# A change to a kernel

A Trainium2 kernel in raw Bass. Each change is traced through the code before it is run; then its result is given, and at the end why.

## The inputs

From the reference program:

~~~python
kernel_name = 'mk_cond_resid_d4_seqx_r4_10edf6'
~~~

The reference program's inputs, by name, type and shape:

~~~text
x: float32 [32, 64, 512]
itok_Bx257_0_4111: int32 [32, 257]
itok_B_37_3939: int32 [32]
itok_B_0_7: int32 [32]
itok_B_0_3: int32 [32]
itok_B_0_6: int32 [32]
L0_cond_Wq: float32 [512, 512]
L0_cond_Wk: float32 [256, 512]
L0_cond_Wv: float32 [256, 512]
L0_cond_Wo: float32 [512, 512]
L0_cond_q_norm_scale: float32 [64]
L0_cond_k_norm_scale: float32 [64]
L0_cond_k_blocks: float32 [4112, 4, 16, 64]
L0_cond_v_blocks: float32 [4112, 4, 16, 64]
L1_cond_weights: float32 [8, 64, 64]
L2_cond_W_base: float32 [512, 512]
L2_cond_Wt: float32 [512, 512]
L2_cond_A: float32 [4, 16, 512]
L2_cond_B_w: float32 [4, 512, 16]
L2_cond_Wp: float32 [512, 512]
L2_cond_scaling: float32 [4]
L3_cond_W: float32 [512, 512]
L3_cond_A: float32 [8, 16, 512]
L3_cond_Bm: float32 [8, 512, 16]
L3_cond_scalings: float32 [8]
~~~

## The kernel

This version passes the check below. Parts that the changes do not touch are left out, as marked.

~~~python
import concourse.bass as bass
from concourse import mybir
from contextlib import ExitStack
import numpy as np
NB, NT, D = 32, 64, 512
G, HD = 4, 64
BLOCK, WINDOW, NSLOT = 16, 256, 257
NPOOL = 16 * NSLOT
TILES = NB // 2
C = D // 128
WS = 21
NW = 5
# ... lines 13 to 15 left out
KP = WK // CH
SP_ = KP // BLOCK
NE2, NE3, RANK = 4, 8, 16
STAGES = 3
WINDOWS = 5
# ... lines 21 to 25 left out
_WIDTHS = [[("ident", 128), ("same_batch", 128), ("of3", NE3)],
# ... lines 27 to 33 left out
def constants():
# ... lines 35 to 43 left out
    put("same_batch", (p[:, None] // 64 == p[None, :] // 64))
    put("of3", (p[:, None] // RANK == np.arange(NE3)[None, :]))
# ... lines 46 to 60 left out
def build(nc, xt, xtok, kvrows, wkv, wq, wo, qs, ks, w1, wbn, wt, a2t, b2t, wpt, s2, w3, a3t, b3t, s3,
          table, kvl, subj, ad2, ad3, const, constf, conste, masks, out):
    f32, i32, f16, f32r = mybir.dt.float32, mybir.dt.int32, mybir.dt.float16, mybir.dt.float32r
    ALU, ACT, AX = mybir.AluOpType, mybir.ActivationFunctionType, mybir.AxisListType.X
    ctx = ExitStack()
    with ctx:
        def sb(name, shape, dt=f32):
            return ctx.enter_context(nc.sbuf_tensor(name, shape, dt))
        def sem(name):
# ... lines 70 to 77 stand in the diff
        cst = [sb("cst", [128, NCONST[0]]), sb("cst_few", [NB, NCONST[1]]), sb("cst_first", [128, NCONST[2]])]
        def con(name, rows=128):
            k, c, w = CONST[name]
            return cst[k][0:rows, c:c + w]
        ident = con("ident")
        wq_s = [sb(f"wq_{w}", [128, C, 512], f32r) for w in ("hi", "lo")]
        wo_s = [sb(f"wo_{w}", [128, C, 512], f32r) for w in ("hi", "lo")]
        wf_s = [sb(f"wf_{w}", [128, C, 512], f32r) for w in ("hi", "lo")]
        t2tab = sb("t2tab", [128, NE2, C, 2, RANK], f32r)
        t3tab = sb("t3tab", [128, NE3, C, 2, RANK], f32r)
# ... lines 88 to 95 left out
        same = part(NB, NW * WX * NB // 2, f16).rearrange("p (j n) -> p j n", j=NW)
# ... lines 97 to 125 left out
        half = sb("half", [128, 8])
        xt_s = [sb(f"xt_s{i}", [128, C, 128]) for i in range(4)]
        xq_s = [sb(f"xq_{w}", [128, C, 128], f32r) for w in ("hi", "lo")]
        sq, t1, t2 = sb("sq", [128, 8, 64]), sb("t1", [128, 8, 64]), sb("t2", [128, 8, 64])
        ss, ms = sb("ss", [128, 8]), sb("ms", [128, 8])
        rstd = [sb(f"rstd{i}", [128, 8]) for i in range(2)]
        qrot = sb("qrot", [128, 512])
        qt_s = [sb(f"qt_s{i}", [128, 512]) for i in range(2)]
        negmax = sb("negmax", [128, G])
        psum_p = [sb(f"psum_p{i}", [128, G]) for i in range(2)]
# ... lines 136 to 145 stand in the diff
        upt = sb("upt", [128, C, 2, 64])
        ct = sb("ct", [128, 64])
        wpt_late = sb("wpt_late", [128, C * 512])
        wpt_s = wpt_late[:].rearrange("p (c n) -> p c n", c=C)
        ctm = wpt_late[:, 0:512].rearrange("p (e r) -> p e r", e=NE3)
        u2f = wpt_late[:, 512:1024]
        u2c = [low2[:], upt[:].rearrange("p c a r -> p (c a r)"), a3_s[:].rearrange("p c r -> p (c r)"), wpt_late[:, 1536:2048]]
        kv_s.append(wpt_late[0:KP, 0:CH * 512].rearrange("p (c n) -> p c n", c=CH))
# ... lines 154 to 159 stand in the diff
        sinx = early("sinx", [128, TILES, 32])
        nsinx = early("nsinx", [128, TILES, 32])
        cosx = early("cosx", [128, TILES, 32])
        wkv_s = early("wkv_s", [128, C, 512])
        kvo = [early(f"kvo{i}", [128, 2, 512]) for i in range(2)]
# ... lines 165 to 182 stand in the diff
        tb = bank[4:6]
        ob = bank[6]
        gb = bank[7]
        names = """l_first l_const l_few l_kvc l_kv l_ad l_scale l_table l_wbn l_w3 l_low l_wt l_wpt l_low3 l_w1tab
            set_dve zeroed row0_stored slot_ready blk_ready blkd_ready blkrow_mm blkrow_ev covered same_ready later_ready
# ... lines 188 to 197 stand in the diff
        l_xt = [sem(f"l_xt{i}") for i in range(4)]
        l_mask = [sem(f"l_mask{i}") for i in range(3)]
        l_w1 = [sem(f"l_w1{i}") for i in range(2)]
        l_sel = [sem(f"l_sel{i}") for i in range(2)]
        kv_stored = [sem(f"kv_stored{i}") for i in range(2)]
        stored = [sem(f"stored{i}") for i in range(2)]
# ... lines 204 to 207 left out
        HW = WX * NB // 2
        HR = WIN_COLS // 2
        def x_count(t):
            return 1 if t == 0 else 4 + t // 4 + (1 if t % 4 else 0)
        def table_half(eng, w, a):
            lo, hi = (nscale[w][:, 32 * h:32 * h + 32].unsqueeze(1).to_broadcast([128, TILES, 32]) for h in (0, 1))
            if a == 0:
                eng.tensor_tensor(costab[w][:, :, 0:32], cosx[:], lo, ALU.mult)
                return eng.tensor_tensor(costab[w][:, :, 32:64], cosx[:], hi, ALU.mult)
            eng.tensor_tensor(sintab[w][:, :, 32:64], sinx[:], lo, ALU.mult)
            return eng.tensor_tensor(sintab[w][:, :, 0:32], nsinx[:], hi, ALU.mult)
        def qb(t):
            return gb if t == 0 else sbk[3]
# ... lines 221 to 223 left out
        def _(sp):
# ... lines 225 to 232 left out
            def load_split(k):
                after(sp, S["split_lo"], k - STAGES + 1)
                sp.dma_start(stage[k % STAGES][:], splits[k][2]).then_inc(l_stage[k % STAGES], 16)
# ... lines 236 to 274 left out
            load_rows(wbn_s, wbn, "l_wbn")
            store_pair(5)
            spread_rows()
            sp.dma_start(b3_s[:], b3t).then_inc(S["l_low3"], 16)
            store_pair(6)
            load_rows(w3_s, w3, "l_w3")
# ... lines 281 to 289 left out
            def load_mask(b):
                after(sp, S["negs_ready"], 4 * (b - 2))
                o = sp.value_load(offi[0:1, b:b + 1], min_val=0, max_val=SHIFT)
                sp.dma_start(mask[b % 3][:], masks[:, bass.ds(o, WK)]).then_inc(l_mask[b % 3], 16)
            def load_tile(t):
                i = t % 2
                after(sp, S["l1_mm"], t - 1)
                for u in range(2):
                    s = sp.value_load(subj_s[0:1, 2 * t + u:2 * t + u + 1], min_val=0, max_val=7)
# ... lines 299 to 305 stand in the diff
                    a3 = sp.value_load(ad3_s[0:1, 2 * t + u:2 * t + u + 1], min_val=0, max_val=NE3 - 1)
                    a23 = sp.value_load(pair_s[0:1, 2 * t + u:2 * t + u + 1], min_val=0, max_val=NE2 * NE3 - 1)
                    for l, tab, a in ((0, ttab2, a2), (1, ttab3, a3)):
# ... lines 309 to 319 stand in the diff
                sp.wait_ge(kv_stored[i], 32 * (PAIRS // 2))
            for b in range(3):
                load_mask(b)
            load_x(2)
            load_x(3)
            load_split(6)
            load_split(7)
            sp.wait_ge(S["w1_ident"], 1)
            sp.dma_start(wtab.rearrange("s c d -> c s d"), w1tab[:]).then_inc(S["u_stored"], 16)
            sp.wait_ge(S["t2_ev"], 1)
# ... lines 330 to 350 stand in the diff
                    sp.dma_start(xtok_s[:], xtok[t]).then_inc(S["l_xtok"], 16)
            store_out(TILES - 2)
            store_out(TILES - 1)
            for i in range(2):
                sp.wait_ge(stored[i], 8 * TILES)
        @block.gpsimd
        def _(pool):
            P = nc.gpsimd
            P.memset(half[:], -0.5)
# ... lines 360 to 366 left out
            for i in range(2):
                P.indirect_dma_start(blk_i[i][:], None, table, bass.IndirectOffsetOnAxis(ap=slots[:, i:i + 1], axis=0),
# ... lines 369 to 374 left out
            P.tensor_tensor(blkd.rearrange("p (s b) -> p s b", b=NB), blk[:].unsqueeze(2).to_broadcast([NB, WX, NB]),
                            con("ident", NB)[:, 0:NB].unsqueeze(1).to_broadcast([NB, WX, NB]), ALU.mult).then_inc(S["blkd_ready"], 1)
            def root(w, value, i):
                pool.wait_ge(S[w + "_ms"], value)
                P.tensor_tensor(rstd[i][:], ms[:], half[:], ALU.pow).then_inc(S[w + "_rstd"], 1)
            def split_low(k):
                pool.wait_ge(S["split_hi"], k + 1)
                P.tensor_tensor(splits[k][1], stage[k % STAGES][:], splits[k][0].bitcast(f32), ALU.subtract).then_inc(S["split_lo"], 1)
# ... lines 383 to 390 left out
            for j in range(NW - 2, NW):
                last = P.tensor_scalar(same[:, j, :], blkrow, blk[:, WS + j:WS + j + 1], None, ALU.is_equal)
            last.then_inc(S["same_ready"], 1)
# ... lines 394 to 400 left out
            def gather(b, new):
                i = b % WINDOWS
                if new:
                    pool.wait_ge(kv_in[i], 96 * (b // WINDOWS) + 48)
                for c in range(CH):
                    P.indirect_dma_start(
                        kv_s[i][:, c, :], None, newkv if new else kvrows,
                        bass.IndirectOffsetOnAxis(ap=idx_all[:, new * CH + c, b:b + 1], axis=0),
                        bounds_check=NB * NT if new else NPOOL * BLOCK - 1, oob_is_err=False,
                    ).then_inc(kv_in[i], 16)
# ... lines 411 to 413 left out
            gather(0, 0)
            root("k", 8, 0)
            gather(1, 0)
# ... lines 417 to 419 left out
            gather(0, 1)
            gather(1, 1)
            gather(2, 0)
            gather(2, 1)
            gather(3, 0)
            def root_query(t):
                root("q", t + 1, 1)
            for k in range(NB):
                if k == 0:
                    root_query(1)
# ... lines 430 to 442 stand in the diff
            act.dma_start(kvc[:, 0:1], kvl.rearrange("(b a) -> b a", a=1)).then_inc(S["l_kvc"], 16)
            act.dma_start(cst[2][:], conste).then_inc(S["l_first"], 16)
            act.dma_start(kvb[:], kvl.partition_broadcast(128)).then_inc(S["l_kv"], 16)
            act.dma_start(cst[0][:], const).then_inc(S["l_const"], 16)
            act.dma_start(cst[1][:], constf).then_inc(S["l_few"], 16)
            def xq_high(t):
                act.wait_ge(l_xt[t % 4], 16 * x_count(t))
                after(act, S["q_mm"], t)
                A.activation(xq_s[0][:], xt_s[t % 4][:], ACT.Copy).then_inc(S["xq_hi"], 1)
            act.wait_ge(S["tab_ready"], 1)
            A.activation(sinx[:], rest[:], ACT.Sin)
            A.activation(nsinx[:], rest[:], ACT.Sin, scale=-1.0)
            A.activation(cosx[:], turns[:], ACT.Sin).then_inc(S["sin_done"], 1)
            xq_high(0)
            def key_pair(i):
                act.wait_ge(S["ka_mm"], 2 * i + 2)
                after(act, S["k_ss"], i)
                A.activation(sq[:].rearrange("p (a g) d -> p a g d", a=2),
                             kpair(i)[:, :, 0:256].rearrange("p a (g d) -> p a g d", g=G), ACT.Square).then_inc(S["k_sq"], 1)
                after(act, kv_stored[i % 2], 32 * (i // 2))
                A.activation(kvo[i % 2][:, :, 256:512], kpair(i)[:, :, 256:512], ACT.Copy).then_inc(S["k_vc"], 1)
            def split_high(k):
                act.wait_ge(l_stage[k % STAGES], 16 * (k // STAGES + 1))
                A.activation(splits[k][0], stage[k % STAGES][:], ACT.Copy).then_inc(S["split_hi"], 1)
            def evac(dst, src, ready, done, value=1):
                act.wait_ge(S[ready], value)
                A.activation(dst, src, ACT.Copy).then_inc(S[done], 1)
# ... lines 470 to 477 left out
            for i in range(2):
                evac(blkrow[:, HW * i:HW * i + HW], bank[6 + i][0:NB, 0:HW], "blkrow_mm", "blkrow_ev")
# ... lines 480 to 489 left out
            A.activation(sq[:], gb[:].rearrange("p (h d) -> p h d", h=8), ACT.Square).then_inc(S["q_sq"], 1)
# ... lines 491 to 494 left out
            evac(upt[:], bank[4][:, 0:256].rearrange("p (c r) -> p c r", c=C).unsqueeze(2).to_broadcast([128, C, 2, 64]), "up_mm", "up_ev")
            evac(t2tab[:, :, :, 0].rearrange("p e c r -> p c e r"), bank[5][:, 0:256].rearrange("p (c e r) -> p c e r", c=C, e=NE2), "t2_mm", "t2_hi")
            xq_high(1)
            def keys_ev(b):
                for p in range(2):
                    act.wait_ge(S["kt_mm"], 2 * b + p + 1)
                    after(act, S["s_mm"], 4 * (b - 2) + 2 * p + 2)
                    A.activation(kt_s[b % 2][p][:], sbk[p][:, 0:WK], ACT.Copy).then_inc(S["kt_ev"], 1)
            def exps(b, g):
                act.wait_ge(S["negs_ready"], 4 * b + g + 1)
                after(act, S["norm_done"], 4 * (b - 2) + g + 1)
                pr = prob[b % 3][:, g, :]
                A.activation(pr, pr, ACT.Exp, bias=negmax[:, g:g + 1], scale=-1.0,
                             accum_out=psum_p[b % 2][:, g:g + 1]).then_inc(S["exp_done"], 1)
            def probs_ev(b, g):
                act.wait_ge(S["pt_mm"], 4 * b + g + 1)
                after(act, S["pv_mm"], b)
                A.activation(pt_s[g][:], tb[g % 2][0:KP, 0:CH * 128].rearrange("p (c q) -> p c q", c=CH),
                             ACT.Copy).then_inc(S["pt_ev"], 1)
# ... lines 514 to 519 stand in the diff
                act.wait_ge(S["q_mm"], t + 1)
                after(act, S["q_ss"], t)
                if t == 1:
                    act.wait_ge(S["k_ss"], PAIRS)
                A.activation(sq[:], qb(t)[:].rearrange("p (h d) -> p h d", h=8), ACT.Square).then_inc(S["q_sq"], 1)
            def queries_ev(t):
                act.wait_ge(S["qt_mm"], t + 1)
                after(act, S["s_mm"], 8 * (t - 1))
                A.activation(qt_s[t % 2][:], sbk[2][:], ACT.Copy).then_inc(S["qt_ev"], 1)
# ... lines 529 to 539 stand in the diff
            queries_ev(0)
            evac(t3tab[:, :, :, 0].rearrange("p e c r -> p c e r"), tb[1][:].rearrange("p (c e r) -> p c e r", c=C, e=NE3), "t3_mm", "t3_hi")
            evac(ct[:], tb[0][:, 0:64], "ct_mm", "ct_ev")
            keys_ev(0)
            act.wait_ge(S["u2f_mm"], 1)
            A.activation(u2f, gb[:], ACT.Copy, scale=s2_s[:]).then_inc(S["u2f_ev"], 1)
# ... lines 546 to 550 left out
            for k in range(NB):
                t, n = k // 2, k + 1
                if k % 2 == 0:
# ... lines 554 to 557 left out
                    if t + 1 < TILES:
                        query_square(t + 1)
                    keys_ev(n)
                    probs_ev(k, 0)
                    probs_ev(k, 1)
                    if k == 0:
# ... lines 564 to 569 stand in the diff
                    if t >= 1:
                        mixed_high(t - 1)
                    if t + 1 < TILES:
                        queries_ev(t + 1)
                    if n < NB:
                        keys_ev(n)
                    probs_ev(k, 0)
                    probs_ev(k, 1)
# ... lines 578 to 592 left out
        def _(dve):
# ... lines 594 to 603 left out
            link(V.tensor_scalar(kvcf[:, 2:3], kvcf[:, 0:1], -16.0, 0.0, ALU.add, ALU.max))
            dve.wait_ge(S["l_first"], 16)
            V.tensor_tensor(kvcf[:, 3:4], kvcf[:, 2:3], con("win", NB), ALU.add)
            link(V.tensor_tensor(kvcf[:, 4:5], kvcf[:, 0:1], con("win", NB), ALU.add))
            V.tensor_copy(slots[:], kvcf[:, 3:5]).then_inc(S["slot_ready"], 1)
            link(V.scalar_tensor_tensor(kvcf[:, 5:6], kvcf[:, 0:1], -16.0, kvcf[:, 1:2], ALU.mult, ALU.add))
# ... lines 610 to 615 left out
            link(V.tensor_scalar(pos[:], pos[:], con("tpos"), None, ALU.add))
            inv = con("inv").unsqueeze(1).to_broadcast([128, TILES, 32])
            link(V.tensor_tensor(ang[:], pos[:].unsqueeze(2).to_broadcast([128, TILES, 32]), inv, ALU.mult))
            MAGIC = 1.5 * 2.0 ** 23
            link(V.tensor_scalar(turns[:], ang[:], float(1.0 / (2.0 * np.pi)), MAGIC, ALU.mult, ALU.add))
            link(V.tensor_scalar(turns[:], turns[:], -MAGIC, None, ALU.add))
# ... lines 622 to 624 left out
            link(V.scalar_tensor_tensor(rest[:], turns[:], -c1, ang[:], ALU.mult, ALU.add))
            link(V.scalar_tensor_tensor(rest[:], turns[:], -c2, rest[:], ALU.mult, ALU.add))
            link(V.scalar_tensor_tensor(rest[:], turns[:], -c3, rest[:], ALU.mult, ALU.add))
            link(V.tensor_scalar(rest[:], rest[:], 3.1415925, -3.1415925, ALU.min, ALU.max))
            link(V.scalar_tensor_tensor(turns[:], rest[:], -1.0, rest[:], ALU.mult, ALU.max))
            V.tensor_scalar(turns[:], turns[:], -1.0, float(np.pi / 2), ALU.mult, ALU.add).then_inc(S["tab_ready"], 1)
            dve.wait_ge(S["l_few"], 16)
            link(V.tensor_scalar(wt_tok[:], con("toff", NB), kvcf[:, 5:6], None, ALU.subtract))
            link(V.tensor_scalar(wt_ge[:], wt_tok[:], 0.0, None, ALU.is_ge))
            link(V.scalar_tensor_tensor(cover[:], wt_tok[:], float(NT), wt_ge[:], ALU.is_lt, ALU.mult))
            V.scalar_tensor_tensor(code[:], wt_tok[:], con("code", NB), cover[:], ALU.add, ALU.mult).then_inc(S["covered"], 1)
            dve.wait_ge(S["l_scale"], 32)
            V.tensor_scalar(nscale["q"][:], nscale["q"][:], 1.0, None, ALU.add)
            V.tensor_scalar(nscale["k"][:], nscale["k"][:], 1.0, None, ALU.add).then_inc(S["scale_ready"], 1)
# ... lines 639 to 643 left out
            V.tensor_tensor(xq_s[1][:], xt_s[0][:], xq_s[0][:].bitcast(f32), ALU.subtract).then_inc(S["xq_lo"], 1)
            def key_pair(i):
                dve.wait_ge(S["k_sq"], i + 1)
                V.reduce_sum(ss[:], sq[:], AX).then_inc(S["k_ss"], 1)
                dve.wait_ge(S["k_ss"], i + 1)
                V.tensor_scalar(ms[:], ss[:], 1.0 / HD, 1e-6, ALU.mult, ALU.add).then_inc(S["k_ms"], 1)
# ... lines 650 to 654 left out
                V.tensor_tensor(to1, src, cos.to_broadcast([128, 2, G, 64]), ALU.mult)
                V.tensor_tensor(to2[:, :, :, 0:32], src[:, :, :, 32:64], sin[:, :, :, 0:32].to_broadcast([128, 2, G, 32]), ALU.mult)
                V.tensor_tensor(to2[:, :, :, 32:64], src[:, :, :, 0:32], sin[:, :, :, 32:64].to_broadcast([128, 2, G, 32]), ALU.mult).then_inc(S["k_t2"], 1)
                dve.wait_ge(S["k_t2"], i + 1)
                V.tensor_tensor(t1[:], t1[:], t2[:], ALU.add).then_inc(S["k_n"], 1)
# ... lines 660 to 662 left out
                V.tensor_tensor(kvo[i % 2][:, :, 0:256].rearrange("p a (g d) -> p a g d", g=G),
                                t1[:].rearrange("p (a g) d -> p a g d", a=2),
                                rstd[0][:].rearrange("p (a g) -> p a g", a=2).unsqueeze(3).to_broadcast([128, 2, G, 64]),
                                ALU.mult).then_inc(S["k_rot"], 1)
            def index_first():
                dve.wait_ge(S["blkrow_ev"], 2)
                for j in range(NW - 2):
                    last = V.tensor_scalar(same[:, j, :], blkrow, blk[:, WS + j:WS + j + 1], None, ALU.is_equal)
                link(last)
            def index_later():
                dve.wait_ge(S["same_ready"], 1)
                V.tensor_tensor(later, same[:, :, WIN_COLS:], con("order", NB).rearrange("p (j e) -> p j e", j=NW),
                                ALU.mult).then_inc(S["later_ready"], 1)
            def index_code():
                dve.wait_ge(S["lose_mm"], 1)
                V.scalar_tensor_tensor(wcode[:], bank[6][0:NB, 0:NW * BLOCK], 0.0, code[:], ALU.is_equal, ALU.mult).then_inc(S["wcode_ready"], 1)
            def index_rows():
                dve.wait_ge(S["win_mm"], 1)
                for i in range(2):
                    h = slice(HR * i, HR * i + HR)
                    w = bank[6 + i][0:BLOCK, 0:HR]
                    has = (qrot, qt_s[0])[i][0:BLOCK, 0:HR]
                    V.tensor_scalar(none[:, h], w, 0.0, float(NONE), ALU.is_equal, ALU.mult)
                    link(V.tensor_scalar(has, w, 0.0, float(NONE), ALU.is_gt, ALU.mult))
                    V.tensor_tensor(rows[:, 1, h], w, none[:, h], ALU.add)
                    link(V.scalar_tensor_tensor(has, blkrow[0:BLOCK, h], float(BLOCK), has, ALU.mult, ALU.add))
                    last = V.tensor_scalar(rows[:, 0, h], has, con("off", BLOCK), None, ALU.add)
                last.then_inc(S["rows_ready"], 1)
            def meta():
                link(V.tensor_scalar(w0f[:], k0f[:], -16.0, 0.0, ALU.add, ALU.max))
                link(V.scalar_tensor_tensor(w0f[:], w0f[:], 16.0, kvf[:], ALU.mult, ALU.subtract))
                V.tensor_scalar(offi[:], w0f[:], float(SHIFT), None, ALU.add).then_inc(S["meta_ready"], 1)
# ... lines 695 to 697 left out
                link(V.scalar_tensor_tensor(adf[:, 2, :], adf[:, 1, :], float(NE2), adf[:, 0, :], ALU.mult, ALU.add))
                V.tensor_copy(pair_s[:], adf[:, 2, :]).then_inc(S["meta_ready"], 1)
                dve.wait_ge(S["l_w1tab"], 16)
                V.tensor_tensor(w1tab[:], w1tab[:], con("ident", NT)[:, 0:NT].unsqueeze(1).to_broadcast([NT, 8, 64]), ALU.add).then_inc(S["w1_ident"], 1)
# ... lines 702 to 713 left out
            def low(hi, dst, src, ready, value, done):
                dve.wait_ge(S[ready], value)
                V.tensor_tensor(dst, src, hi.bitcast(f32), ALU.subtract).then_inc(S[done], 1)
            def split_low(k):
                dve.wait_ge(S["split_lo"], k)
                low(splits[k][0], splits[k][1], stage[k % STAGES][:], "split_hi", k + 1, "split_lo")
            def query_first(t):
# ... lines 721 to 725 left out
                V.tensor_tensor(t1[:], src, cos.to_broadcast([128, 8, 64]), ALU.mult)
                V.tensor_tensor(t2[:, :, 0:32], src[:, :, 32:64], sin[:, :, 0:32].to_broadcast([128, 8, 32]), ALU.mult)
                V.tensor_tensor(t2[:, :, 32:64], src[:, :, 0:32], sin[:, :, 32:64].to_broadcast([128, 8, 32]), ALU.mult).then_inc(S["q_t2"], 1)
            def query_sums(t):
                V.reduce_sum(ss[:], sq[:], AX).then_inc(S["q_ss"], 1)
                dve.wait_ge(S["q_ss"], t + 1)
                V.tensor_scalar(ms[:], ss[:], 1.0 / HD, 1e-6, ALU.mult, ALU.add).then_inc(S["q_ms"], 1)
                dve.wait_ge(S["q_t2"], t + 1)
                V.tensor_tensor(t1[:], t1[:], t2[:], ALU.add).then_inc(S["q_n"], 1)
            def query_last(t):
# ... lines 736 to 738 left out
                V.tensor_tensor(qrot[:].rearrange("p (h d) -> p h d", h=8), t1[:],
                                rstd[1][:].unsqueeze(2).to_broadcast([128, 8, 64]), ALU.mult).then_inc(S["q_rot"], 1)
# ... lines 741 to 745 left out
            for c in range(C):
                d = wbn_s[:, c, 128 * c:128 * c + 128]
                last = V.tensor_tensor(d, d, ident, ALU.add)
            last.then_inc(S["wb_ident"], 1)
            query_last(0)
            key_pair(7)
            split_low(4)
# ... lines 753 to 758 stand in the diff
                bank[5][:, 0:256].rearrange("p (c e r) -> p c e r", c=C, e=NE2), "t2_hi", 1, "t2_ev")
            dve.wait_ge(S["l_w3"], 16 * C)
            for c in range(C):
                d = w3_s[:, c, 128 * c:128 * c + 128]
                last = V.tensor_tensor(d, d, ident, ALU.add)
            last.then_inc(S["w3_ident"], 1)
            xq_low(1)
            low(t3tab[:, :, :, 0].rearrange("p e c r -> p c e r"), t3tab[:, :, :, 1].rearrange("p e c r -> p c e r"),
                tb[1][:].rearrange("p (c e r) -> p c e r", c=C, e=NE3), "t3_hi", 1, "t3_ev")
            dve.wait_ge(S["ct_ev"], 1)
            V.tensor_tensor(ctm, ct[:].unsqueeze(1).to_broadcast([128, NE3, 64]),
# ... lines 770 to 775 stand in the diff
                V.tensor_tensor_reduce(out=prob[b % 3][:, g, :], in0=sbk[g][:, 0:WK], in1=mask[b % 3][:],
                                       scale=-1.0 / 16, scalar=3.0e38, op0=ALU.add, op1=ALU.min,
                                       accum_out=negmax[:, g:g + 1]).then_inc(S["negs_ready"], 1)
            def scale(b, p):
                dve.wait_ge(S["exp_done"], 4 * b + 2 * p + 2)
                V.reciprocal(rinv[b % 2][:, 2 * p:2 * p + 2], psum_p[b % 2][:, 2 * p:2 * p + 2]).then_inc(S["rinv_ready"], 1)
                dve.wait_ge(S["rinv_ready"], 2 * b + p + 1)
                for g in (2 * p, 2 * p + 1):
                    pr = prob[b % 3][:, g, :]
                    V.tensor_scalar(pr, pr, rinv[b % 2][:, g:g + 1], None, ALU.mult).then_inc(S["norm_done"], 1)
            def attn_low(t):
                low(ot_s[0][:].rearrange("p k (u t) -> p u k t", u=2), ot_s[1][:].rearrange("p k (u t) -> p u k t", u=2),
                    ob[:].rearrange("p (u k t) -> p u k t", u=2, k=4), "ot_hi", t + 1, "ot_lo")
# ... lines 789 to 806 stand in the diff
            combine(1)
            scale(0, 0)
            scale(0, 1)
            fold_low(0)
            combine(2)
# ... lines 812 to 814 left out
            for k in range(NB):
# ... lines 816 to 819 left out
                if k % 2 == 0:
# ... lines 821 to 823 left out
                        query_first(t + 1)
                        query_sums(t + 1)
                    if t >= 1:
                        residual(t - 1)
                    if k == 0:
# ... lines 829 to 834 stand in the diff
                    if t >= 1:
                        mixed_low(t - 1)
                    if t + 2 < TILES:
                        xq_low(t + 2)
                    if n < NB:
                        for g in range(G):
                            soft(n, g)
                    if t >= 1:
                        ranks(t - 1)
# ... lines 844 to 849 stand in the diff
            ranks(TILES - 1)
        @block.tensor
        def _(pe):
            mm = nc.tensor.matmul
            def dense(to, lhs, rhs):
                for c in range(C):
                    last = mm(to, lhs(c), rhs(c), start=(c == 0), stop=(c == C - 1))
                return last
            def dense3(to, lhs, rhs, more=False):
                for c in range(C):
                    for a, b in ((0, 0), (0, 1), (1, 0)):
                        last = mm(to, lhs(a, c), rhs(b, c), start=(c == 0 and a == b), stop=(c == C - 1 and a == 1 and not more))
                return last
            def key_tile(n):
# ... lines 864 to 869 left out
                for c in range(C):
                    if n == 0:
                        pe.wait_ge(l_wkv[c], 16)
                    last = mm(to, xt_s[n % 4][:, c, :], wkv_s[:, c, :], start=(c == 0), stop=(c == C - 1))
                last.then_inc(S["ka_mm"], 1)
# ... lines 875 to 878 left out
            def queries_t(t):
# ... lines 880 to 882 left out
                for k in range(4):
                    last = nc.tensor.transpose(o[:, k // 2, k % 2], qrot[:, 128 * k:128 * k + 128], ident)
                last.then_inc(S["qt_mm"], 1)
            def index_blocks():
                pe.wait_ge(S["blkd_ready"], 1)
                pe.wait_ge(S["l_few"], 16)
                for i in range(2):
                    last = mm(bank[6 + i][0:NB, 0:HW], con("ones", NB), blkd[:, HW * i:HW * i + HW], start=True, stop=True)
                last.then_inc(S["blkrow_mm"], 1)
            def index_lose():
                pe.wait_ge(S["later_ready"], 1)
                pe.wait_ge(S["covered"], 1)
                for j in range(NW):
                    for k in range(NW):
                        last = mm(bank[6][0:NB, BLOCK * j:BLOCK * j + BLOCK], later[:, k, NB * j:NB * j + NB],
                                  cover[:, BLOCK * k:BLOCK * k + BLOCK], start=(k == 0), stop=(k == NW - 1))
                last.then_inc(S["lose_mm"], 1)
            def index_win():
                pe.wait_ge(S["wcode_ready"], 1)
                for i in range(2):
                    for j in range(NW):
                        last = mm(bank[6 + i][0:BLOCK, 0:HR], wcode[:, BLOCK * j:BLOCK * j + BLOCK], same[:, j, HR * i:HR * i + HR],
                                  start=(j == 0), stop=(j == NW - 1))
                last.then_inc(S["win_mm"], 1)
# ... lines 907 to 922 left out
            def turned(to, w, r, n):
                for k in range(C):
                    last = dense(to[:, n * k:n * k + n], lambda c: w[:, c, 128 * k:128 * k + 128], lambda c: r[:, c, :])
                return last
# ... lines 927 to 942 left out
            turned(bank[5], wbn_s, a3_s, 128).then_inc(S["t3_mm"], 1)
            pe.wait_ge(S["w3_ident"], 1)
            dense(gb[:], lambda c: upt[:, c].rearrange("p e r -> p (e r)"), lambda c: w3_s[:, c, :]).then_inc(S["u2f_mm"], 1)
            def combined(j):
                pe.wait_ge(S["ct_ev"], 2)
                pe.wait_ge(S["b3_scaled"], 1)
                pe.wait_ge(S["t3_ev"], 1)
                after(pe, S["comb_ev"], j - 1)
                mm(tb[j % 2][:], ctm[:, 2 * j:2 * j + 2, :], b3_s[:], start=True, stop=True).then_inc(S["comb_mm"], 1)
            def fold(k):
                after(pe, S["wf_ev"], k)
                if k == 1:
                    pe.wait_ge(S["u2f_ev"], 1)
                dense((gb if k else ob)[:], lambda c: wbn_s[:, c, 128 * k:128 * k + 128], lambda c: w3_s[:, c, :]).then_inc(S["wf_mm"], 1)
            def keys_t(b):
                pe.wait_ge(kv_in[b % WINDOWS], 96 * (b // WINDOWS + 1))
                after(pe, S["negs_ready"], 4 * b)
                for p in range(2):
                    for c in range(CH):
                        last = nc.tensor.transpose(sbk[p][:, KP * c:KP * c + KP], kv_s[b % WINDOWS][:, c, 128 * p:128 * p + 128],
                                                   ident[0:KP, 0:KP])
                    last.then_inc(S["kt_mm"], 1)
            def scores(b):
# ... lines 966 to 972 left out
                for g in range(G):
                    p, h = g // 2, g % 2
                    r = slice(64 * h, 64 * h + 64)
                    cols = slice(256 * p + 128 * u, 256 * p + 128 * u + 128)
                    mm(sbk[g][:, 0:WK], qt_s[t % 2][r, cols], kt_s[b % 2][p][r, :], start=True, stop=True).then_inc(S["s_mm"], 1)
            def probs_t(b, g):
                pe.wait_ge(S["norm_done"], 4 * b + g + 1)
                after(pe, S["pt_ev"], 4 * b + g - 1)
                if g == 0 and b % 2 == 0:
                    after(pe, S["z_ready"], b // 2 - 1)
                for c in range(CH):
                    last = nc.tensor.transpose(tb[g % 2][0:KP, 128 * c:128 * c + 128], prob[b % 3][:, g, KP * c:KP * c + KP], ident)
                last.then_inc(S["pt_mm"], 1)
            def values(b):
                t, u = b // 2, b % 2
                after(pe, S["ot_lo"], t)
                for p in range(2):
                    pe.wait_ge(S["pt_ev"], 4 * b + 2 * p + 2)
                    for c in range(CH):
                        for h in range(2):
                            g = 2 * p + h
                            col = 256 * u + 128 * p
                            last = mm(ob[64 * h:64 * h + 64, col:col + 128], kv_s[b % WINDOWS][:, c, 256 + 64 * g:320 + 64 * g],
                                      pt_s[g][:, c, :], start=(c == 0), stop=(c == CH - 1))
                last.then_inc(S["pv_mm"], 1)
            def project(t):
                pe.wait_ge(S["ot_lo"], t + 1)
                if t == 0:
                    pe.wait_ge(S["wf_ev"], C)
                after(pe, S["xo_ready"], t)
                dense3(gb[:], lambda p, c: ot_s[p][:, c, :], lambda p, c: wo_s[p][:, c, :]).then_inc(S["wo_mm"], 1)
            def mix(t):
                pe.wait_ge(S["x1_ready"], t + 1)
                pe.wait_ge(l_w1[t % 2], 32 * (t // 2 + 1))
                for c in range(C):
                    last = mm(gb[:, 128 * c:128 * c + 128], x1[:, 128 * c:128 * c + 128], w1i[t % 2][:], start=True, stop=True)
                last.then_inc(S["l1_mm"], 1)
            def base(t):
                pe.wait_ge(S["x2_lo"], t + 1)
                dense3(gb[:], lambda p, c: x2_s[p][:, c, :], lambda p, c: wf_s[p][:, c, :], more=True)
            def ranks(t, b):
# ... lines 1014 to 1027 stand in the diff
            combined(1)
            fold(0)
            combined(2)
            combined(3)
            pe.wait_ge(S["comb_ev"], NE3 // 2)
            for k in range(NB):
                t, n = k // 2, k + 1
                if k % 2 == 0:
# ... lines 1036 to 1047 left out
                    if k == 0:
                        pe.wait_ge(S["wf_ev"], 1)
# ... lines 1050 to 1079 left out
def kernel(x, itok_Bx257_0_4111, itok_B_37_3939, itok_B_0_7, itok_B_0_3, itok_B_0_6,
# ... lines 1081 to 1095 left out
    arrays = dict(
# ... lines 1097 to 1106 left out
        a2t=chunks(np.asarray(L2_cond_A).reshape(NE2 * RANK, D).T),
        b2t=chunks(np.asarray(L2_cond_B_w).transpose(1, 0, 2).reshape(D, NE2 * RANK)),
        wpt=chunks(np.asarray(L2_cond_Wp).T),
        s2=np.tile(np.repeat(np.asarray(L2_cond_scaling), RANK), 2)[:, None],
        w3=chunks(np.asarray(L3_cond_W).T),
        a3t=chunks(np.asarray(L3_cond_A).reshape(NE3 * RANK, D).T),
        b3t=np.ascontiguousarray(np.asarray(L3_cond_Bm).transpose(0, 2, 1).reshape(NE3 * RANK, D)),
        s3=np.repeat(np.asarray(L3_cond_scalings), RANK)[:, None],
# ... lines 1115 to 1122 left out
    args = {n: nc.dram_tensor(n + "_dram", a.shape, mybir.dt.from_np(a.dtype), kind="ExternalInput").ap()
            for n, a in arrays.items()}
    out = nc.dram_tensor("out_dram", (TILES, 128, D), mybir.dt.float32, kind="ExternalOutput").ap()
# ... lines 1126 to 1128 left out
~~~

## The check

Each version is built for the chip and then run in the instruction-level simulator with its race detector on. The run must end, and the outputs must be finite and agree with the reference within bounds. A version can fail by a data race, a semaphore race, a deadlock, NaN or inf, wrong values, a read of memory that it has not written, or a refusal by the build. The simulator fills memory that was never written with NaN and refuses most reads of bytes that still belong to an earlier tile.

## Change 1, to the kernel above

~~~diff
--- before.py
+++ after.py
@@ -70,8 +70,8 @@
             return ctx.enter_context(nc.semaphore(name))
         newkv = nc.dram_tensor("newkv", [NB * NT + 1, 2 * G * HD], f32).ap()
         newkv_t = newkv[1:NB * NT + 1, :].rearrange("(n p) f -> n p f", p=128)
-        utab2 = nc.dram_tensor("utab2", [NE3 * NE2, RANK, 512], f32).ap()
-        utab3 = nc.dram_tensor("utab3", [NE3, RANK, 512], f32).ap()
+        utab2 = nc.dram_tensor("utab2", [NE3 * NE2, RANK, 2, 512], f32).ap()
+        utab3 = nc.dram_tensor("utab3", [NE3, RANK, 2, 512], f32).ap()
         ttab2 = nc.dram_tensor("ttab2", [NE2, 128, C, 2 * RANK], f32).ap()
         ttab3 = nc.dram_tensor("ttab3", [NE3, 128, C, 2 * RANK], f32).ap()
         wtab = nc.dram_tensor("wtab", [8, NT, NT], f32).ap()
@@ -136,10 +136,6 @@
         rinv = [sb(f"rinv{i}", [128, G]) for i in range(2)]
         w1i = [sb(f"w1i{i}", [128, 128]) for i in range(2)]
         stage = [sb(f"stage{i}", [128, 512]) for i in range(STAGES)]
-        wbn_late = sb("wbn_late", [128, C * 512])
-        wbn_s = wbn_late[:].rearrange("p (c n) -> p c n", c=C)
-        w3_late = sb("w3_late", [128, C * 512])
-        w3_s = w3_late[:].rearrange("p (c n) -> p c n", c=C)
         low2 = sb("low2", [128, 512])
         a2_s, b2_s = (low2[:, 256 * i:256 * i + 256].rearrange("p (c r) -> p c r", c=C) for i in range(2))
         a3_s, b3_s = sb("a3_s", [128, C, 128]), sb("b3_s", [128, 512])
@@ -154,6 +150,7 @@
         early_ctx = ctx.enter_context(ExitStack())
         def early(name, shape, dt=f32):
             return early_ctx.enter_context(nc.sbuf_tensor(name, shape, dt))
+        wbn_s, w3_s = early("wbn_s", [128, C, 512]), early("w3_s", [128, C, 512])
         ang = early("ang", [128, TILES, 32])
         turns = early("turns", [128, TILES, 32])
         rest = early("rest", [128, TILES, 32])
@@ -165,18 +162,25 @@
         costab["k"], sintab["k"] = early("kcos", [128, TILES, 64]), early("ksin", [128, TILES, 64])
         wt_s = early("wt_s", [128, C, 512])
         early_ctx.close()
+        x1 = sb("x1", [128, 512])
+        usel = [sb(f"usel{i}", [128, 2, 512], f32r) for i in range(2)]
+        xo = [sb(f"xo{i}", [128, 512]) for i in range(2)]
+        zh, zl = sb("zh", [128, 128], f32r), sb("zl", [128, 128], f32r)
+        zsum = sb("zsum", [128, 2 * C * 512 - 7 * 512 - 256])
         prob = [sb(f"prob{i}", [128, G, WK]) for i in range(3)]
         kt_s = [[sb(f"kt_s{i}{p}", [128, WK]) for p in range(2)] for i in range(2)]
         pt_s = [sb(f"pt_s{i}", [KP, CH, 128]) for i in range(G)]
         mask = [sb(f"mask{i}", [128, WK]) for i in range(3)]
         ot_s = [sb(f"ot_{w}", [128, 4, 128], f32r) for w in ("hi", "lo")]
-        x1 = wbn_late[:, 0:512]
         xtok_s = stage[0]
-        x2_s = [sb(f"x2_{w}", [128, C, 128], f32r) for w in ("hi", "lo")]
-        xo = [w3_late[:, 1024 + 512 * i:1536 + 512 * i] for i in range(2)]
-        zm = w3_late[:, 0:128]
+        x2 = sb("x2", [128, 2, C, 128], f32r)
+        x2_s = [x2[:, i] for i in range(2)]
         tsel = [sb(f"tsel{i}", [128, C, 4, 2 * RANK], f32r) for i in range(2)]
-        usel = [stage[1][:], wbn_late[:, 512:1024]]
+        u2p = [[x2[:, i].rearrange("p c t -> p (c t)") for i in range(2)],
+               [ot_s[i][:].rearrange("p k t -> p (k t)") for i in range(2)],
+               [tsel[i][:].rearrange("p c v r -> p (c v r)") for i in range(2)],
+               [u2c[i].bitcast(f32r) for i in range(2)]]
+        b3p = [prob[2][:].rearrange("p g k -> p (g k)")[:, 512 * i:512 * i + 512].bitcast(f32r) for i in range(2)]
         banks = ctx.enter_context(nc.psum_tensor("banks", [128, 8, 512], f32))
         bank = [banks[:, i] for i in range(8)]
         sbk = bank[0:4]
@@ -188,10 +192,10 @@
             lose_mm wcode_ready win_mm rows_ready idx_ready tab_ready scale_ready sin_done qtab_ready meta_ready w1_ident
             ka_mm k_sq k_vc k_ss k_ms k_rstd k_t2 k_n k_rot
             wb_ident w3_ident split_hi split_lo up_mm up_ev t2_mm t2_hi t2_ev t3_mm t3_hi t3_ev ct_mm ct_ev u2f_mm u2f_ev
-            b3_scaled comb_mm comb_ev wf_mm wf_hi wf_ev u_stored
+            b3_scaled b3_hi b3_parts comb_mm comb_ev u2_hi u2_parts wf_mm wf_hi wf_ev u_stored
             l_xtok xq_hi xq_lo q_mm q_sq q_ss q_ms q_rstd q_t2 q_n q_rot qt_mm qt_ev
             kt_mm kt_ev s_mm negs_ready exp_done rinv_ready norm_done pt_mm pt_ev pv_mm ot_hi ot_lo
-            wo_mm x1_ready l1_mm x2_hi x2_lo z_mm z_ready out_mm xo_ready""".split()
+            wo_mm x1_ready l1_mm x2_hi x2_lo z_mm z_clear z_hi z_ready out_mm xo_ready""".split()
         S = {n: sem(n) for n in names}
         l_wkv = [sem(f"l_wkv{i}") for i in range(C)]
         l_stage = [sem(f"l_stage{i}") for i in range(STAGES)]
@@ -299,7 +303,8 @@
                     h = slice(64 * u, 64 * u + 64)
                     sp.dma_start(w1i[i][h, h], wtab[bass.ds(s, 1)].rearrange("a c n -> (a c) n")).then_inc(l_w1[i], 16)
                 after(sp, S["out_mm"], t - 1)
-                if t == 1:
+                if t == 0:
+                    store_tables()
                     sp.wait_ge(S["wf_mm"], C)
                 for u in range(2):
                     a2 = sp.value_load(ad2_s[0:1, 2 * t + u:2 * t + u + 1], min_val=0, max_val=NE2 - 1)
@@ -309,11 +314,11 @@
                         sp.dma_start(tsel[i][:, :, 2 * u + l].bitcast(f32),
                                      tab[bass.ds(a, 1)].rearrange("a p c r -> (a p) c r")).then_inc(l_sel[i], 16)
                     for l, tab, a in ((0, utab2, a23), (1, utab3, a3)):
-                        sp.dma_start(usel[i][64 * u + 32 * l:64 * u + 32 * l + 32, :],
-                                     tab[bass.ds(a, 1)].to_broadcast([2, RANK, 512])).then_inc(l_sel[i], 16)
+                        sp.dma_start(usel[i][64 * u + 32 * l:64 * u + 32 * l + 32].bitcast(f32),
+                                     tab[bass.ds(a, 1)].to_broadcast([2, RANK, 2, 512])).then_inc(l_sel[i], 16)
             def store_out(t):
                 sp.wait_ge(S["xo_ready"], t + 1)
-                sp.dma_start(out[t], xo[t % 2]).then_inc(stored[t % 2], 16)
+                sp.dma_start(out[t], xo[t % 2][:]).then_inc(stored[t % 2], 16)
             sp.wait_ge(S["meta_ready"], 2)
             load_x(1)
             for i in range(2):
@@ -330,21 +335,27 @@
             sp.dma_start(ttab2.rearrange("e p c r -> p e (c r)"), t2tab[:].bitcast(f32).rearrange("p e c h r -> p e (c h r)")).then_inc(S["u_stored"], 16)
             sp.wait_ge(S["t3_ev"], 1)
             sp.dma_start(ttab3.rearrange("e p c r -> p e (c r)"), t3tab[:].bitcast(f32).rearrange("p e c h r -> p e (c h r)")).then_inc(S["u_stored"], 16)
-            sp.wait_ge(S["b3_scaled"], 1)
-            sp.dma_start(utab3, b3_s[:]).then_inc(S["u_stored"], 16)
-            for j in range(NE3 // 2):
-                sp.wait_ge(S["comb_ev"], j + 1)
-                sp.dma_start(utab2[8 * j:8 * j + 8], u2c[j]).then_inc(S["u_stored"], 16)
-            sp.wait_ge(S["u_stored"], 16 * 8)
+            sp.wait_ge(S["b3_parts"], 1)
+            for v in range(2):
+                sp.dma_start(utab3[:, :, v], b3p[v].bitcast(f32)).then_inc(S["u_stored"], 16)
             sp.wait_ge(S["split_lo"], len(splits))
+            def store_tables():
+                for j in range(NE3 // 2):
+                    sp.wait_ge(S["u2_parts"], j + 1)
+                    for v in range(2):
+                        sp.dma_start(utab2[8 * j:8 * j + 8, :, v], u2p[j][v].bitcast(f32)).then_inc(S["u_stored"], 16)
+                sp.wait_ge(S["u_stored"], 16 * 13)
             for k in range(NB):
                 t = k // 2
                 if k >= 1 and k + 2 < NB:
                     load_mask(k + 2)
+                if k == 1:
+                    load_tile(0)
                 if k % 2 == 0:
                     if t >= 2:
                         store_out(t - 2)
-                    load_tile(t)
+                    if k:
+                        load_tile(t)
                     if t + 4 < TILES:
                         load_x(t + 4)
                     after(sp, S["x1_ready"], t)
@@ -430,13 +441,13 @@
                     pool.wait_ge(S["comb_ev"], NE3 // 2)
                     gather(4, 0)
                     continue
-                if k + 2 < NB:
-                    gather(k + 2, 1)
                 if k + 4 < NB:
                     pool.wait_ge(S["pv_mm"], k)
                     gather(k + 4, 0)
                 if k % 2 == 0 and k // 2 + 1 < TILES:
                     root_query(k // 2 + 1)
+                if k + 2 < NB:
+                    gather(k + 2, 1)
         @block.scalar
         def _(act):
             A = nc.scalar
@@ -514,6 +525,8 @@
             def attn_high(t):
                 act.wait_ge(S["pv_mm"], 2 * t + 2)
                 after(act, S["wo_mm"], t)
+                if t == 0:
+                    act.wait_ge(S["u_stored"], 16 * 13)
                 A.activation(ot_s[0][:].rearrange("p k (u t) -> p u k t", u=2), ob[:].rearrange("p (u k t) -> p u k t", u=2, k=4),
                              ACT.Copy).then_inc(S["ot_hi"], 1)
             def query_square(t):
@@ -529,11 +542,11 @@
             def mixed_high(t):
                 act.wait_ge(S["l1_mm"], t + 1)
                 after(act, S["out_mm"], t)
-                A.activation(x2_s[0][:], gb[:].rearrange("p (c t) -> p c t", c=C), ACT.Copy).then_inc(S["x2_hi"], 1)
+                A.activation(x2_s[0], gb[:].rearrange("p (c t) -> p c t", c=C), ACT.Copy).then_inc(S["x2_hi"], 1)
             def out_ev(t):
                 act.wait_ge(S["out_mm"], t + 1)
                 after(act, stored[t % 2], 16 * (t // 2))
-                A.activation(xo[t % 2], gb[:], ACT.Copy).then_inc(S["xo_ready"], 1)
+                A.activation(xo[t % 2][:], gb[:], ACT.Copy).then_inc(S["xo_ready"], 1)
             def fold_high(k):
                 act.wait_ge(S["wf_mm"], k + 1)
                 A.activation(wf_s[0][:, k], (gb if k else ob)[:], ACT.Copy).then_inc(S["wf_hi"], 1)
@@ -564,6 +577,9 @@
                         fold_high(1)
                     probs_ev(k, 2)
                     probs_ev(k, 3)
+                    if k == 0:
+                        for j in range(NE3 // 2):
+                            evac(u2p[j][0], u2c[j], "comb_ev", "u2_hi", j + 1)
                     for g in range(G):
                         exps(n, g)
                 else:
@@ -753,6 +769,13 @@
             split_low(5)
             dve.wait_ge(S["l_low3"], 32)
             V.tensor_scalar(b3_s[:], b3_s[:], s3_s[:], None, ALU.mult).then_inc(S["b3_scaled"], 1)
+            def b3_split():
+                dve.wait_ge(S["b3_scaled"], 1)
+                V.tensor_copy(b3p[0], b3_s[:]).then_inc(S["b3_hi"], 1)
+                dve.wait_ge(S["b3_hi"], 1)
+                V.tensor_tensor(b3p[1], b3_s[:], b3p[0].bitcast(f32), ALU.subtract).then_inc(S["b3_parts"], 1)
+            def combined_low(j):
+                low(u2p[j][0], u2p[j][1], u2c[j], "u2_hi", j + 1, "u2_parts")
             def xq_low(t):
                 low(xq_s[0][:], xq_s[1][:], xt_s[t % 4][:], "xq_hi", t + 1, "xq_lo")
             low(t2tab[:, :, :, 0].rearrange("p e c r -> p c e r"), t2tab[:, :, :, 1].rearrange("p e c r -> p c e r"),
@@ -770,6 +793,8 @@
                             con("of3").unsqueeze(2).to_broadcast([128, NE3, 64]), ALU.mult).then_inc(S["ct_ev"], 1)
             def soft(b, g):
                 dve.wait_ge(l_mask[b % 3], 16 * (b // 3 + 1))
+                if b == 2 and g == 0:
+                    dve.wait_ge(S["u_stored"], 16 * 5)
                 dve.wait_ge(S["s_mm"], 4 * b + g + 1)
                 after(dve, S["exp_done"], 4 * (b - 1) + g + 1)
                 after(dve, S["pt_mm"], 4 * (b - 3) + g + 1)
@@ -789,18 +814,37 @@
             def residual(t):
                 dve.wait_ge(S["wo_mm"], t + 1)
                 dve.wait_ge(S["l_xtok"], 16 * (t + 1))
-                V.tensor_tensor(x1, gb[:], xtok_s[:], ALU.add).then_inc(S["x1_ready"], 1)
+                V.tensor_tensor(x1[:], gb[:], xtok_s[:], ALU.add).then_inc(S["x1_ready"], 1)
             def mixed_low(t):
-                low(x2_s[0][:], x2_s[1][:], gb[:].rearrange("p (c t) -> p c t", c=C), "x2_hi", t + 1, "x2_lo")
+                low(x2_s[0], x2_s[1], gb[:].rearrange("p (c t) -> p c t", c=C), "x2_hi", t + 1, "x2_lo")
             def ranks(t):
                 dve.wait_ge(S["z_mm"], t + 1)
-                V.tensor_tensor(zm, tb[0][:, 0:128], con("same_batch"), ALU.mult).then_inc(S["z_ready"], 1)
+                z = tb[0][0:64, 0:256].rearrange("p (u a t) -> p u a t", u=2, a=2)
+                own = [slice(64 * u, 64 * u + 64) for u in range(2)]
+                if t >= 1:
+                    dve.wait_ge(S["out_mm"], t)
+                for u in range(2):
+                    V.tensor_copy(zh[own[u], own[u]], z[:, u, 0])
+                    last = V.reduce_sum(zsum[own[u], 0:64], z[:, u].rearrange("p a t -> p t a"), AX)
+                last.then_inc(S["z_hi"], 1)
+                dve.wait_ge(S["z_hi"], t + 1)
+                for u in range(2):
+                    last = V.tensor_tensor(zl[own[u], own[u]], zsum[own[u], 0:64], zh[own[u], own[u]].bitcast(f32), ALU.subtract)
+                last.then_inc(S["z_ready"], 1)
+            def ranks_clear():
+                dve.wait_ge(S["wf_mm"], C)
+                for half in (zh, zl):
+                    for u in range(2):
+                        h, o = slice(64 * u, 64 * u + 64), slice(64 - 64 * u, 128 - 64 * u)
+                        last = V.tensor_scalar(half[h, o], con("same_batch")[h, o], 0.0, None, ALU.mult)
+                last.then_inc(S["z_clear"], 1)
             def fold_low(k):
                 low(wf_s[0][:, k], wf_s[1][:, k], (gb if k else ob)[:], "wf_hi", k + 1, "wf_ev")
             def combine(j):
                 dve.wait_ge(S["comb_mm"], j + 1)
                 dve.wait_ge(S["u2f_ev"], 1)
                 V.scalar_tensor_tensor(u2c[j], tb[j % 2][:], s2_s[:], u2f, ALU.mult, ALU.add).then_inc(S["comb_ev"], 1)
+            b3_split()
             for g in range(G):
                 soft(0, g)
             combine(0)
@@ -829,6 +873,9 @@
                         fold_low(1)
                     for g in range(G):
                         soft(n, g)
+                    if k == 0:
+                        for j in range(NE3 // 2):
+                            combined_low(j)
                     if t + 1 < TILES:
                         query_last(t + 1)
                 else:
@@ -844,6 +891,7 @@
                     if k == 1:
                         fold_low(2)
                         fold_low(3)
+                        ranks_clear()
             attn_low(TILES - 1)
             residual(TILES - 1)
             mixed_low(TILES - 1)
@@ -1014,14 +1062,18 @@
                 pe.wait_ge(l_sel[t % 2], 128 * (t // 2 + 1))
                 pe.wait_ge(S["x2_lo"], t + 1)
                 pe.wait_ge(S["pt_ev"], min(4 * b + 3, 4 * NB))
-                for a in range(2):
+                for u in range(2):
                     for c in range(C):
-                        last = mm(tb[0][:, 0:128], tsel[t % 2][:, c].rearrange("p v r -> p (v r)"), x2_s[a][:, c, :],
-                                  start=(a == 0 and c == 0), stop=(a == 1 and c == C - 1))
+                        last = mm(tb[0][0:64, 128 * u:128 * u + 128].rearrange("p (a t) -> p a t", a=2),
+                                  tsel[t % 2][:, c, 2 * u:2 * u + 2].rearrange("p v r -> p (v r)"), x2[:, :, c, 64 * u:64 * u + 64],
+                                  start=(c == 0), stop=(c == C - 1))
                 last.then_inc(S["z_mm"], 1)
             def up(t):
                 pe.wait_ge(S["z_ready"], t + 1)
-                mm(gb[:], zm, usel[t % 2][:, :], start=False, stop=True).then_inc(S["out_mm"], 1)
+                pe.wait_ge(S["z_clear"], 1)
+                for a, b in ((0, 0), (0, 1), (1, 0)):
+                    last = mm(gb[:], (zh, zl)[a][:], usel[t % 2][:, b], start=False, stop=(a == 1))
+                last.then_inc(S["out_mm"], 1)
             keys_t(0)
             scores(0)
             combined(0)
~~~

### Trace

1. Hunks in order.
- `utab2`, `utab3` gain a dimension of 2 (high and low parts).
- `wbn_late`/`w3_late` are dropped. `wbn_s`, `w3_s` become early buffers, and `x1`, `usel`, `xo`, `zh`, `zl`, `zsum` are allocated after `early_ctx.close()`.
- `x2` becomes one f32r tensor; the aliases `u2p` and `b3p` (in `prob[2]`) are new.
- New semaphores: `b3_hi b3_parts u2_hi u2_parts z_clear z_hi`.
- SP: `store_tables()` is called inside `load_tile(0)`, which moves to k=1. The old `wait_ge(S["u_stored"], 16 * 8)` before the loop goes.
- Pool: `gather(k + 2, 1)` moves later in the trip.
- ACT: `attn_high(0)` waits `16 * 13`; four `evac(u2p[j][0], u2c[j], ...)` at k=0.
- DVE: `b3_split`, `combined_low`, a `u_stored` wait in `soft(2, 0)`, new `ranks`, `ranks_clear`.
- PE: `ranks` writes `tb[0][0:64, 0:256]`; `up` runs three matmuls into `gb`.

2. Overlay of the early weights. Late floats: x1 512, usel 2048, xo 1024, zh and zl 256, zsum 4096 − 3584 − 256 = 256; total 4096. This equals `wbn_s` plus `w3_s` (2 × 2048). `prob` therefore starts over `ang` and the buffers after it, and total space does not grow. Are the weights dead before the first late write? Their last printed reads are the folds, counted by `wf_mm`. `usel` waits `S["wf_mm"], C` in `load_tile(0)`; `ranks_clear` waits the same; `residual(0)` follows `project(0)`, which waits `wf_ev` C; `xo` follows `out_mm`. These close.

3. `b3p` in `prob[2]`. Two spans of 512 need G·WK ≥ 1024; WK is left out, but it exceeds WINDOW = 256, judging by its use. The overlaid early buffers depend on that size. `wkv_s` is last read by the key matmuls; DVE has passed `key_pair(7)`, which needs `k_sq` 8, and ACT gives that after `ka_mm` 16. `b3_split` waits its own `b3_scaled` and `b3_hi`. The chain holds as far as printed.

4. Count of `u_stored`: wtab, ttab2, ttab3 are 3 DMAs, utab3 is 2, making 5; utab2 is 4 × 2 = 8, making 13. Both constants, `16 * 5` and `16 * 13`, are the intended totals. Can `16 * 5` be met by other increments? `soft(2, 0)` runs after `combined_low(0..3)` on DVE, so `u2_parts` is already 4 and SP may have issued all eight utab2 stores. SP does not wait for the first five to land. The Trainium skill's DMA page says completion is not FIFO per issuing engine and that sharing one semaphore among in-flight DMAs lets a wait pass early. So the 80 may come partly from utab2 stores while a utab3 store still reads `prob[2]`. This is a real weakness, possible rather than certain by time.

5. The removed wait before the loop. It also ordered the `wtab` store before its readers. Now `load_tile(0)` first runs `sp.dma_start(w1i[i][h, h], wtab[bass.ds(s, 1)]...)` for u = 0, 1, and only afterwards reaches `if t == 0: store_tables()`, whose last line waits `16 * 13`.
Does an earlier wait cover it? SP passes `t2_ev`, `t3_ev`, `b3_parts`, `split_lo`, then `load_mask(3)` with `negs_ready` 4. Those come from engines that have not waited on `u_stored`: DVE first does so in `soft(2, 0)`, ACT in `attn_high(0)`. The store `dma_start(wtab..., w1tab[:])` and the load sit on the same SP queue, and the DMA page says two DMAs through one queue are not ordered for write-then-read. Nothing orders the DRAM write of `wtab` with this read.

6. The split of the combined tables. ACT at k=0 runs `evac(u2p[j][0], u2c[j], "comb_ev", "u2_hi", j + 1)` for j = 0..3; each waits only `comb_ev`. DVE runs `combined_low(j)`, which waits `u2_hi` ≥ j+1 and then reads both `u2p[j][0]` and `u2c[j]`.
Destinations: j=0 is `x2`, j=1 `ot_s`, j=2 `tsel`, j=3 `u2c[0]` and `u2c[1]`. `u2c[0]` is `low2[:]`.
Trip j=3 on ACT: the wait is `comb_ev` ≥ 4, then it writes `low2`. Trip j=0 on DVE: `low(u2p[0][0], u2p[0][1], u2c[0], "u2_hi", 1, ...)` reads `low2`. Is there a wait in ACT for `u2_parts` ≥ 1 before j=3? None is printed; only SP reads that semaphore. `evac` holds just its one wait and the activation. ACT's earlier waits at k=0 in `probs_ev(0, 0..3)` concern `pt_mm`, which rests on `norm_done` of b=0, produced before the DVE loop; those in `query_square(1)`, `keys_ev(1)` and `fold_high(1)` rest on no later DVE work either. So ACT can write `low2` while DVE has not yet subtracted part 0. The write and the read of `low2` are unordered.
For j=3 on DVE, the write to `u2c[1]` follows DVE's own read in `combined_low(1)`, so that alias is ordered by the queue and by its waits; only the ACT side fails.

7. Deadlock test. `attn_high(0)` waits on SP's stores; SP at k=1 needs `negs_ready` 4 and `u2_parts` 4, which DVE gives at k=0 after `soft(1, g)`. `u2_hi` comes from ACT at k=0 before `exps(1, g)`; DVE's `soft(1, g)` needs `exp_done` up to 4 only, from b=0. `soft(2, 0)` needs five stores that depend on nothing later. No cycle is seen.

8. New rank path. `mm` has a stationary of 128 × 64 f32r and a moving operand 2 × 64 columns wide into `tb[0][0:64, 128u : 128u+128]`. The two groups use disjoint columns and run one after the other, so a later start does not disturb finished data. DVE reads `tb[0]` after `z_mm`, each op with one PSUM input. `zh`/`zl` off-diagonal blocks are cleared under `z_clear`; diagonal blocks are written before `z_ready`. `V.tensor_scalar(half[h, o], con("same_batch")[h, o], 0.0, ...)` reads finite constants. The rewrite of `zh` for t ≥ 1 waits `out_mm` t. These close.

9. Pool's moved gather keeps its own `kv_in` wait of +48 before the new rows, and each trip that issued it before still does. Nothing breaks there.

10. Weighing. Two unordered accesses are visible: ACT's write of `low2` against DVE's read in `combined_low(0)`, and the `w1i` load from `wtab` before its store is waited for. Both arise on every schedule as missing orderings, at k=0 and SP's k=1. The ambiguous `16 * 5` wait comes later, in `soft(2, 0)`. Wrong values could follow from the `low2` overwrite, but the detector would meet the race first. The forecast is a data race.

Verdict before the run: it fails with a data race (chance of passing: 4 in 100).

### Result

The version failed with a data race.

~~~text
RaceCondition: Single-core race (core 0)
READ(wtab) without proper synchronization with prior op WRITE(wtab) that updates u_stored to 16, but this READ only waited on u_stored >= 0. Both are SDMA packets (numbered per (queue, engine) ring, over the whole run, in the order their producers registered them): prior is packets on HWDGE queue of SP (qSPDynamicHW) engines 0,1,2,3,4,5,6,7,8,9,10,11,12,13,14,15 (#79 on engine 0); current is packets on HWDGE queue of SP (qSPDynamicHW) engines 0,1,2,3,4,5,6,7,8,9,10,11,12,13,14,15 (#87 on engine 0): same ring (engine 0), but no packet from #79 up to (not including) #87 carries DMB, and a bit on [cut]
Prior Instruction I-206 :  SP DMACopy wait:S[w1_ident]>=1 out=[dt.float32@wtab_set:[[64, 64], [4096, 8], [1, 64]]] in=[dt.float32@w1tab_set:[[512, 64], [64, 8], [1, 64]]] queue=qSPDynamicHW mode=Copy oob_is_err=True cce_op=AluOpType.bypass single_packet=False ant_dge_precooked=False  update:S[u_stored]+=16
Current Instruction I-244 :  SP DMACopy out=[dt.float32@w1i0_set:[[128, 64], [1, 64]], R64[SP_bcreg0_lo:SP_bcreg0_hi]] in=[dt.float32@wtab_set:R[SP_tmp_242][[64, 64], [1, 64]], R64[SP_bcreg0_lo:SP_bcreg0_hi]] queue=qSPDynamicHW mode=Copy oob_is_err=True cce_op=AluOpType.bypass single_packet=False ant_dge_precooked=False  update:S[l_w10]+=16
~~~

## Trying a fix

Step 5 found it: I-206 writes `wtab`, and I-244 reads it into `w1i` having waited for `u_stored` 0. The message is cut. A pre-loop wait for 80 also cures step 4's `prob[2]` weakness. Step 6's `low2` overwrite needs ACT to await `u2_parts` 1.

~~~diff
--- before.py
+++ after.py
@@ -339,4 +339,5 @@
             for v in range(2):
                 sp.dma_start(utab3[:, :, v], b3p[v].bitcast(f32)).then_inc(S["u_stored"], 16)
+            sp.wait_ge(S["u_stored"], 16 * 5)
             sp.wait_ge(S["split_lo"], len(splits))
             def store_tables():
@@ -580,4 +581,6 @@
                     if k == 0:
                         for j in range(NE3 // 2):
+                            if j == 3:
+                                act.wait_ge(S["u2_parts"], 1)
                             evac(u2p[j][0], u2c[j], "comb_ev", "u2_hi", j + 1)
                     for g in range(G):
~~~

SP has issued exactly five stores when it waits for 80, so `wtab` has landed before any `w1i` load, and the eight later increments follow the counted ones, which makes the wait in `soft(2, 0)` sound. ACT's new wait rests on `combined_low(0)`, which needs only `u2_hi` 1 and DVE work fed by earlier ACT steps, so no cycle shows. No space changes. The left-out lines of the early buffers and the matmul order could still hide another fault. Chance of passing: 77 in 100.

The patched version failed with a data race.

~~~text
RaceCondition: Single-core race (core 0)
WRITE(upt) without proper synchronization with prior op READ(upt) which is DVE instruction #175, but this WRITE is only synchronized with DVE instructions through #174.
Prior Instruction I-4941 : DVE TensorTensor wait:S[u2_hi]>=2 out=[dt.float32r@ot_lo_set:[[512, 128], [1, 512]]] in=[dt.float32@upt_set:[[512, 128], [1, 512]], dt.float32@ot_hi_set:[[512, 128], [1, 512]]] op=AluOpType.subtract  update:S[u2_parts]++1
Current Instruction I-4945 : DVE TensorTensor wait:S[u2_hi]>=4 out=[dt.float32r@upt_set:[[512, 128], [1, 512]]] in=[dt.float32@wpt_late_set+1536:[[2048, 128], [1, 512]], dt.float32@low2_set:[[512, 128], [1, 512]]] op=AluOpType.subtract  update:S[u2_parts]++1
~~~

### A second try, on top of the first

The `wtab` race is gone, and a fault that it hid now shows; the first patch fell short by accepting step 6's claim that DVE's queue orders `upt`. The prior I-4941, DVE #175, is `combined_low(1)`: it waits `u2_hi` 2, reads `upt` as `u2c[1]` and writes `ot_lo`. The current I-4945 is `combined_low(3)`: it waits `u2_hi` 4, and writes `u2p[3][1]`, the same `upt`. It is synchronized with DVE only through #174. ACT raises `u2_hi` without hearing that the second subtraction finished; the first patch's `u2_parts` 1 covers `combined_low(0)` alone. The alias in `u2p` set this off. DVE must hear its own completions: `u2_parts` j before `combined_low(j)` counts every earlier increment, as `split_low` does with `split_lo`. ACT's write to `low2` is already covered by its wait.

~~~diff
--- before.py
+++ after.py
@@ -779,4 +779,5 @@
                 V.tensor_tensor(b3p[1], b3_s[:], b3p[0].bitcast(f32), ALU.subtract).then_inc(S["b3_parts"], 1)
             def combined_low(j):
+                after(dve, S["u2_parts"], j)
                 low(u2p[j][0], u2p[j][1], u2c[j], "u2_hi", j + 1, "u2_parts")
             def xq_low(t):
~~~

Before `combined_low(3)` DVE waits for `u2_parts` 3, so the read of `upt` in `combined_low(1)` has completed. Each wait counts only increments already issued on DVE, so it cannot block for ever and leaves no uncounted earlier increment. The later reuses of `x2`, `ot_s`, `tsel` and `zsum` rest on `u_stored` 208, `wo_mm` or `out_mm`. Overlays that rest on left-out lines, and the new matmul shapes, remain the risk. Chance of passing: 77 in 100.

The patched version passed the check.

The run confirms that the `upt` race is gone and that no cycle arises; the patched version was not run on a chip. The two patches together cure both reported races, with slightly more order than needed: `combined_low(3)` needs `u2_parts` 2 and waits for 3, and the waits at j = 1 and 2 protect no printed access. SP's wait for 80 gives up entering its loop before the five stores land. ACT's `low2` wait was not tested alone.

## Why change 1 failed

The deciding rule is in the Trainium skill's DMA page: a DMA that reads what an earlier DMA wrote must follow a wait on its semaphore, the same queue being no substitute. The passing kernel's wait for `16 * 8` before the loop protected the load; its successor, `16 * 13`, stands after the two `w1i` loads.

The second fault has a rule of its own: to the check, issue order on DVE does not order a write after an earlier DVE read of the same bytes. The write must follow an explicit drain of DVE or a wait that carries that read's completion, and a semaphore raised by ACT carries it only if ACT's increment is itself ordered after that completion, directly or through another engine. Before the change `upt` was not a destination of the low parts.

A chip could load stale `wtab` bytes; not run. Whether a chip would meet the `upt` fault is not shown: the run bears out only that the check flags it.

The trace in hindsight. The forecast was right, and step 5 decided it: the `w1i` load precedes the wait that covers the `wtab` store.

Step 6, "ordered by the queue and by its waits", is false about the waits: `combined_low(3)` waits only `u2_hi` >= 4, which ACT gives. Its "only the ACT side fails" is false with it. The run of the first try stopped on it.

The ACT write of `low2` in step 6 and the mixed `16 * 5` count in step 4 stand from the code; no run showed either. The patched version has neither: ACT waits `u2_parts` 1 before the fourth evac, and SP waits for 80 before it issues a utab2 store, so the later increments follow those that `soft(2, 0)` counts.

Step 7 is loose about `negs_ready` 4: `soft(0, g)` gives it before the DVE loop, and only `u2_parts` 4 comes at k=0 after `soft(1, g)`; its finding of no cycle is unaffected. Step 3's size of WK rested on a left-out line. The recounts 5, 13 and 4096 hold.

To carry over. When a wait on DMA stores to DRAM is moved into a later helper, list every load of those tables and check that each is issued after the wait, since the same queue does not order them. When a buffer becomes an alias, check its earlier reads on the writing engine too.
